# A change to a kernel

A Trainium2 kernel in raw Bass. Each change is traced through the code before it is run; then its result is given, and at the end why.

## The inputs

From the reference program:

~~~python
kernel_name = 'mk_vit_tower_d1_tok_img1024_r4_d382f7'
~~~

The reference program's inputs, by name, type and shape:

~~~text
x: float32 [16, 3, 96, 96]
L0_tok_W: float32 [256, 768]
L0_tok_b: float32 [256]
L0_attn_ln1_w: float32 [256]
L0_attn_ln1_b: float32 [256]
L0_attn_ln2_w: float32 [256]
L0_attn_ln2_b: float32 [256]
L0_attn_att_tmk: float32 [1, 1, 256]
L0_attn_att_tmv: float32 [1, 1, 256]
L0_attn_att_tmr: float32 [1, 1, 256]
L0_attn_time_decay: float32 [256]
L0_attn_time_first: float32 [256]
L0_attn_Wk: float32 [256, 256]
L0_attn_Wv: float32 [256, 256]
L0_attn_Wr: float32 [256, 256]
L0_attn_Wo: float32 [256, 256]
L0_attn_ffn_tmk: float32 [1, 1, 256]
L0_attn_ffn_tmr: float32 [1, 1, 256]
L0_attn_Wkey: float32 [1024, 256]
L0_attn_Wrec: float32 [256, 256]
L0_attn_Wval: float32 [256, 1024]
L0_ffn_w_gate: float32 [768, 256]
L0_ffn_w_up: float32 [768, 256]
L0_ffn_w_down: float32 [256, 768]
~~~

## The kernel

This version passes the check below. Parts that the changes do not touch are left out, as marked.

~~~python
import concourse.bass as bass
from concourse import mybir
from contextlib import ExitStack
P = 128
D = 256
FB = D // P
IMGS, TOK = 16, 36
NT = IMGS * TOK
PATCH = 3 * 16 * 16
PK = PATCH // P
WARM = 12
WARM2, WARM3 = 6, 10
WARM4, WARM5 = 8, 14
PIECES = 3
CH = 2
CI = IMGS // CH
CT = NT // CH
TP = TOK + 1
PW = CI * TP
HK = 1024 // P
FF = 768
FK = FF // P
QB = 32
NQB = FF * D // P // QB
LN_EPS = 1e-5
NEG = -1e38
RND = 1.5 * 2.0 ** 23
WTOP = 1024.0
QMAX = 32767.0
TINY = 1e-12
VECS = ["L0_tok_b", "L0_attn_ln1_w", "L0_attn_ln1_b", "L0_attn_ln2_w", "L0_attn_ln2_b", "L0_attn_att_tmk",
        "L0_attn_att_tmv", "L0_attn_att_tmr", "L0_attn_time_decay", "L0_attn_time_first", "L0_attn_ffn_tmk",
        "L0_attn_ffn_tmr"]
def build(nc, patches_d, vecs_d, wtok_d, wk_d, wv_d, wr_d, wo_d, wrec_d, wkey_d, wval_d, wgate_d, wup_d,
# ... lines 35 to 37 left out
    ALU = mybir.AluOpType
    ACT = mybir.ActivationFunctionType
    AX = mybir.AxisListType
    ctx = ExitStack()
    with ctx:
        def sb(name, *shape, dtype=fp32):
            return ctx.enter_context(nc.sbuf_tensor(name, list(shape), dtype))
        def sem(name):
            return ctx.enter_context(nc.semaphore(name))
        front = sb("front", P, PK * (NT + D))
        patches = front[:, 0:PK * NT].rearrange("p (c k t) -> p c k t", c=CH, k=PK)
        wtok = front[:, PK * NT:PK * (NT + D)].rearrange("p (k n) -> p k n", k=PK)
# ... lines 50 to 59 left out
        tok_b, ln1_w, ln1_b, ln2_w, ln2_b, tmk, tmv, tmr, decay, first, ftmk, ftmr = (
            vecs[:, i, :] for i in range(len(VECS)))
# ... lines 62 to 73 left out
        dev = sb("dev", P, FB, NT)
# ... lines 75 to 77 left out
        hn = sb("hn", P, FB, IMGS, TP)
        dm = sb("dm", P, FB, NT)
        xk, xv, xr = (sb(n, P, FB, NT) for n in ("xk", "xv", "xr"))
        PT = FB * IMGS * TP
        arena = sb("arena", P, 12 * PT)
        def padded(i, n=1):
            return arena[:, i * PT:(i + n) * PT].rearrange("p (b i t) -> p b i t", i=IMGS, t=TP)
# ... lines 85 to 90 left out
        def plain(i):
            return arena[:, i * PT:i * PT + FB * NT].rearrange("p (b t) -> p b t", t=NT)
# ... lines 93 to 96 left out
        tmp = sb("tmp", P, FB, NT)
        def big(i):
            return arena[:, i * FK * NT:(i + 1) * FK * NT].rearrange("p (k t) -> p k t", t=NT)
        gate, up, sig = big(0), big(1), big(2)
        def half(t, n, dtype):
            w = FK * NT // 2
            return t[:, n * w:(n + 1) * w].bitcast(dtype).rearrange("p (k t) -> p k t", t=NT)
# ... lines 104 to 118 left out
        ps = ctx.enter_context(nc.psum_tensor("ps", [P, 8, 512], fp32))
# ... lines 120 to 122 left out
        dma = {n: sem(n) for n in names}
# ... lines 124 to 129 left out
        (tok_done, mean_done, var_done, k_done, v_done, r_done, o_done, rec_done, key_done, val_done) = (
            sem(n) for n in ("tok_done", "mean_done", "var_done", "k_done", "v_done", "r_done", "o_done",
                             "rec_done", "key_done", "val_done"))
        gate_done, up_done, down_done = sem("gate_done"), sem("up_done"), sem("down_done")
        h_ready, dev_ready, sq_ready, ln_ready, rstd_ready = (
            sem(n) for n in ("h_ready", "dev_ready", "sq_ready", "ln_ready", "rstd_ready"))
        norm_ready, x0_ready, hn_ready, dm_ready, mix_ready = (
            sem(n) for n in ("norm_ready", "x0_ready", "hn_ready", "dm_ready", "mix_ready"))
        kp_ready, v_ready, z_ready, abs_ready, ea_ready = (
            sem(n) for n in ("kp_ready", "v_ready", "z_ready", "abs_ready", "ea_ready"))
# ... lines 140 to 158 left out
        tq_ready, uq_ready, prod_ready, oq_ready, ohi_ready, olo_ready, out_sc_ready, out_ready = (
            sem(n) for n in ("tq_ready", "uq_ready", "prod_ready", "oq_ready", "ohi_ready", "olo_ready",
                             "out_sc_ready", "out_ready"))
        def cols(t, c):
            return t[:, :, c * CT:(c + 1) * CT]
        def imgs(t, c, b=None):
            t = cols(t, c) if b is None else t[:, b, c * CT:(c + 1) * CT]
            return t.rearrange("p b (i t) -> p b i t" if b is None else "p (i t) -> p i t", t=TOK)
        def now(t, c, b=None):
            s = slice(c * CI, (c + 1) * CI)
            return t[:, :, s, 1:TP] if b is None else t[:, b, s, 1:TP]
        def before(t, c, b=None):
            s = slice(c * CI, (c + 1) * CI)
            return t[:, :, s, 0:TOK] if b is None else t[:, b, s, 0:TOK]
        def run(t, c, b):
            return t[:, b, c * CI:(c + 1) * CI, :].rearrange("p i t -> p (i t)")
        def bank(n, count=1):
            return ps[:, n, 0:CT] if count == 1 else ps[:, n:n + count, 0:CT]
        def bank_imgs(n):
            return ps[:, n:n + 2, 0:CT].rearrange("p b (i t) -> p b i t", t=TOK)
        def twice(ap):
            return ap.unsqueeze(1).to_broadcast([P, FB, CT])
        TOKB, MEAN1, VAR1 = (0, 2), (4, 5), (6, 7)
        KB, VB, RB = (0, 6), (2, 0), (4, 2)
        WTB = (0, 1, 0, 1, 0, 1, 0, 1, 2)
        OB, MEAN2, VAR2, RECB, KEYB, VALB = (6, 0), (2, 0), (3, 1), (4, 0), (2, 3), (6, 4)
        MEAN3, VAR3 = (6, 2), (7, 3)
        MEAN, VAR = (MEAN1, MEAN2, MEAN3), (VAR1, VAR2, VAR3)
        MXT, TOPB = 6, 7
        block = ctx.enter_context(nc.Block())
        @block.sync
        def _(sp):
            for j in range(PIECES):
                s = slice(j * PK // PIECES, (j + 1) * PK // PIECES)
                sp.dma_start(wtok[:, s, :], wtok_d[:, s, :]).then_inc(dma["in_wtok%d" % j], 16)
                sp.dma_start(patches[:, 0, s, :], patches_d[:, 0, s, :]).then_inc(dma["in_patch0_%d" % j], 16)
            sp.dma_start(patches[:, 1, :, :], patches_d[:, 1, :, :]).then_inc(dma["in_patch1"], 16)
            sp.dma_start(wk[:, :, :], wk_d).then_inc(dma["in_wk"], 16)
            sp.dma_start(wv[:, :, :], wv_d).then_inc(dma["in_wv"], 16)
            sp.dma_start(wr[:, :, :], wr_d).then_inc(dma["in_wr"], 16)
            sp.dma_start(wo[:, :, :], wo_d).then_inc(dma["in_wo"], 16)
            sp.dma_start(wrec[:, :, :], wrec_d).then_inc(dma["in_wrec"], 16)
            sp.dma_start(wkey[:, :, :], wkey_d).then_inc(dma["in_wkey"], 16)
            sp.dma_start(wval[:, :, :], wval_d).then_inc(dma["in_wval"], 16)
            for i, w in enumerate((wgate_d, wup_d, wdown_d)):
                sp.dma_start(ffn_raw[:, i, :], w).then_inc(dma["in_ffn%d" % i], 16)
            for c in range(CH):
                for m in range(FB):
                    sp.wait_ge(out_ready, FB * c + m + 1)
                    sp.dma_start(out_d[:, m, c * CT:(c + 1) * CT], x0[:, m, c * CT:(c + 1) * CT])\
                        .then_inc(dma["stored"], 16)
            sp.wait_ge(dma["stored"], 16 * CH * FB)
        @block.gpsimd
        def _(pool):
# ... lines 213 to 218 left out
            pool.affine_select(out=ident[:, :], in_=ident[:, :], compare_op=ALU.not_equal, fill=1.0, base=0,
                               pattern=[[-1, P]], channel_multiplier=1).then_inc(ident_ready, 1)
            pool.memset(hn[:, :, :, 0:1], 0.0).then_inc(const_ready, 1)
            pool.memset(kp[:, :, :, 0:1], NEG).then_inc(const_ready, 1)
            for j in (0, 1):
# ... lines 224 to 226 left out
            def divide(i):
                w3 = ffn_raw[:, i, :].rearrange("p (n q) -> p n q", q=QB)
                pool.wait_ge(binv_ready, i + 1)
                pool.tensor_tensor(w3, w3, binv[:, i, :].unsqueeze(2).to_broadcast([P, NQB, QB]),
                                   ALU.mult).then_inc(wdiv_ready, 1)
            def rescale(i):
                w3 = ffn_raw[:, i, :].rearrange("p (n q) -> p n q", q=QB)
                pool.wait_ge(wround_ready, i + 1)
                pool.wait_ge(brel_ready, i + 1)
                pool.tensor_tensor(w3, w3, bmax[:, i, :].unsqueeze(2).to_broadcast([P, NQB, QB]),
                                   ALU.mult).then_inc(wq_ready, 1)
            def bonus(c):
                pool.wait_ge(exp23_ready, c + 1)
                pool.wait_ge(v_ready, c + 1)
                pool.tensor_tensor(imgs(tmp, c), now(ex[3], c), imgs(v, c), ALU.mult).then_inc(n2_ready, 1)
            def outer_norm(c):
                pool.wait_ge(rstd_ready, c + 1)
                pool.tensor_tensor(cols(x0, c), cols(dev, c), twice(lnr[:, c, 0, :]), ALU.mult)\
                    .then_inc(x0_ready, 1)
            def bring(c):
                pool.wait_ge(exp01_ready, c + 1)
                pool.wait_ge(v_ready, c + 1)
                pool.tensor_tensor(now(ev, c), now(ex[1], c), imgs(v, c), ALU.mult).then_inc(ev_ready, 1)
            def numerator(c):
                pool.wait_ge(n2_ready, c + 1)
                pool.wait_ge(part_ready, 2 * c + 2)
                pool.tensor_tensor(cols(num, c), cols(num, c), cols(tmp, c), ALU.add).then_inc(num_ready, 1)
# ... lines 254 to 261 left out
            def hx(c):
                pool.wait_ge(x1_ready, c + 1)
                pool.tensor_tensor(cols(h, c), cols(h, c), cols(x0, c), ALU.add).then_inc(hx_ready, 1)
            def squares(c):
                for m in range(HK):
                    pool.wait_ge(relu_ready, HK * c + m + 1)
                    t = hidden[:, m, c * CT:(c + 1) * CT]
                    pool.tensor_tensor(t, t, t, ALU.mult).then_inc(hid_ready, 1)
            hx(0)
            divide(0)
# ... lines 272 to 284 left out
        def _(act):
            act.dma_start(vecs[:, :, :], vecs_d).then_inc(dma["in_vecs"], 16)
            act.preload_act_table_set("natural_log_exp_and_others")
            act.wait_ge(dma["in_vecs"], 16)
            act.activation(wneg[:, :], decay, ACT.Exp).then_inc(wneg_ready, 1)
            act.wait_ge(const_ready, 4)
            def embed(c, b):
                act.wait_ge(tok_done, FB * c + b + 1)
                act.activation(h[:, b, c * CT:(c + 1) * CT], bank(TOKB[c] + b), ACT.Identity,
                               bias=tok_b[:, b:b + 1]).then_inc(h_ready, 1)
            def square(n, c):
                act.wait_ge(dev_ready, CH * n + c + 1)
                act.activation(cols(sq, c), cols(dev, c), ACT.Square).then_inc(sq_ready, 1)
            def rstd(n, c):
                act.wait_ge(var_done, CH * n + c + 1)
                t = lnr[:, c, 0, :]
                act.activation(t, bank(VAR[n][c]), ACT.Ln, bias=eps1[:, :]).then_inc(ln_ready, 1)
                if n == 0:
                    act.activation(lnr[:, c, 1, :], bank(VAR[n][c]), ACT.Ln, bias=eps2[:, :],
                                   scale=1.0 + LN_EPS).then_inc(ln_ready, 1)
                    t = lnr[:, c, :, :]
                    act.wait_ge(ln_ready, 2 * (c + 1))
                else:
                    act.wait_ge(ln_ready, 2 * CH + CH * (n - 1) + c + 1)
                act.activation(t, t, ACT.Exp, scale=-0.5).then_inc(rstd_ready, 1)
            def affine(n, c):
                act.wait_ge(norm_ready, CH * n + c + 1)
                for b in range(FB):
                    w, o = ((ln1_w, ln1_b), (ln2_w, ln2_b))[n]
                    act.activation(now(hn, c, b), imgs(tmp if n == 0 else dev, c, b), ACT.Identity, bias=o[:, b:b + 1],
                                   scale=w[:, b:b + 1]).then_inc(hn_ready, 1)
            def key_out(c):
                act.wait_ge(k_done, c + 1)
                act.activation(now(kp, c), bank_imgs(KB[c]), ACT.Copy).then_inc(kp_ready, 1)
            def value_out(c):
                act.wait_ge(v_done, c + 1)
                act.activation(cols(v, c), bank(VB[c], 2), ACT.Copy).then_inc(v_ready, 1)
            def receptance_out(c):
                act.wait_ge(r_done, c + 1)
                act.activation(cols(z, c), bank(RB[c], 2), ACT.Copy).then_inc(z_ready, 1)
                act.activation(cols(ea, c), bank(RB[c], 2), ACT.Abs).then_inc(abs_ready, 1)
                act.wait_ge(abs_ready, c + 1)
                act.activation(cols(ea, c), cols(ea, c), ACT.Exp, scale=-1.0).then_inc(ea_ready, 1)
            def exps01(c):
                act.wait_ge(arg01_ready, c + 1)
                act.activation(now(ex01, c), now(ex01, c), ACT.Exp).then_inc(exp01_ready, 1)
            def exps23(c):
                act.wait_ge(diff_ready, FB * (c + 1))
                act.activation(now(ex[2], c), now(ex[3], c), ACT.Relu).then_inc(arg2_ready, 1)
                act.wait_ge(arg2_ready, c + 1)
                act.activation(now(ex[3], c), now(ex[3], c), ACT.Relu, scale=-1.0).then_inc(arg3_ready, 1)
                act.wait_ge(arg3_ready, c + 1)
                act.activation(now(ex23, c), now(ex23, c), ACT.Exp, scale=-1.0).then_inc(exp23_ready, 1)
            def lnden(c):
                act.wait_ge(scaled_ready, c + 1)
                act.activation(cols(den, c), cols(den, c), ACT.Ln).then_inc(lnden_ready, 1)
            def quot(c):
                act.wait_ge(logq_ready, c + 1)
                act.activation(cols(den, c), cols(den, c), ACT.Exp).then_inc(quot_ready, 1)
            def weights_out(g0, g1):
                flat = ffn_hi[:, :, :].rearrange("p a b -> p (a b)")
                for g in range(g0, g1):
                    act.wait_ge(wt_done, g + 1)
                    act.activation(flat[:, g * 512:(g + 1) * 512], ps[:, WTB[g], :], ACT.Copy)\
                        .then_inc(wt_hi_ready, 1)
            def soft(c):
                act.wait_ge(rec_done, c + 1)
                act.wait_ge(logq_ready, c + 1)
                act.wait_ge(scaled_ready, c + 1)
                act.activation(cols(z, c), bank(RECB[c], 2), ACT.Copy).then_inc(z_ready, 1)
                act.activation(cols(ea, c), bank(RECB[c], 2), ACT.Abs).then_inc(abs_ready, 1)
                act.wait_ge(abs_ready, CH + c + 1)
                act.activation(cols(ea, c), cols(ea, c), ACT.Exp, scale=-1.0).then_inc(ea_ready, 1)
                act.wait_ge(ea_ready, CH + c + 1)
                act.activation(cols(ea, c), cols(ea, c), ACT.Ln, bias=1.0).then_inc(soft_ready, 1)
            def recsig(c):
                act.wait_ge(logsig_ready, c + 1)
                act.activation(cols(ea, c), cols(ea, c), ACT.Exp).then_inc(recsig_ready, 1)
            def relu(c, m):
                act.wait_ge(key_done, HK * c + m + 1)
                if c == 0 and m == 0:
                    act.wait_ge(tok_done, FB * CH)
                act.activation(hidden[:, m, c * CT:(c + 1) * CT], bank(KEYB[m % 2]), ACT.Relu)\
                    .then_inc(relu_ready, 1)
            embed(0, 0)
            embed(0, 1)
            square(0, 0)
            embed(1, 0)
            rstd(0, 0)
            affine(0, 0)
            embed(1, 1)
            square(0, 1)
            key_out(0)
            rstd(0, 1)
            value_out(0)
            exps01(0)
            affine(0, 1)
            exps23(0)
            receptance_out(0)
            key_out(1)
            lnden(0)
            quot(0)
            value_out(1)
            receptance_out(1)
            exps01(1)
            exps23(1)
            square(1, 0)
            rstd(1, 0)
            lnden(1)
            affine(1, 0)
            quot(1)
            soft(0)
            for m in range(4):
                relu(0, m)
            square(1, 1)
            recsig(0)
            relu(0, 4)
            relu(0, 5)
            rstd(1, 1)
            relu(0, 6)
            affine(1, 1)
            relu(0, 7)
            soft(1)
            relu(1, 0)
            recsig(1)
            for m in range(1, 4):
                relu(1, m)
            square(2, 0)
            for m in range(4, 6):
                relu(1, m)
            rstd(2, 0)
            for m in range(6, HK):
                relu(1, m)
# ... lines 418 to 423 left out
            def evacuate(dst, i, done, ready, m):
                for c in range(CH):
                    act.wait_ge(done, CH * m + c + 1)
                    act.activation(dst[:, m, c * CT:(c + 1) * CT], bank((CH * m + c) % 6), ACT.Copy,
                                   scale=wrow[:, i, m:m + 1]).then_inc(ready, 1)
            def to_int(dst, src, i, m, ready):
                act.activation(dst[:, m, :], src[:, m, :], ACT.Copy, scale=fac[:, i:i + 1]).then_inc(ready, 1)
            act.wait_ge(wrow_ready, 3 * 2)
            for m in range(FK):
# ... lines 433 to 451 left out
        def _(dve):
            def round_weights(i):
                dve.wait_ge(dma["in_ffn%d" % i], 16)
                w3 = ffn_raw[:, i, :].rearrange("p (n q) -> p n q", q=QB)
                dve.tensor_reduce(bmax[:, i, :], w3, AX.X, ALU.max, apply_absolute_value=True)\
                    .then_inc(bmax_ready, 1)
                dve.wait_ge(bmax_ready, i + 1)
                dve.tensor_scalar(bmax[:, i, :], bmax[:, i, :], 1.0 / 7.0, TINY, ALU.mult, ALU.max)\
                    .then_inc(bscale_ready, 1)
                dve.wait_ge(bscale_ready, i + 1)
                dve.reciprocal(binv[:, i, :], bmax[:, i, :]).then_inc(binv_ready, 1)
            def row_scales(i):
                blocks = FK if i < 2 else FB
                s3 = bmax[:, i, :].rearrange("p (m n) -> p m n", m=blocks)
                dve.tensor_reduce(wrow[:, i, 0:blocks], s3, AX.X, ALU.max).then_inc(wrow_ready, 1)
                dve.wait_ge(wrow_ready, 2 * i + 1)
                dve.reciprocal(wrinv[:, i, 0:blocks], wrow[:, i, 0:blocks]).then_inc(wrinv_ready, 1)
                dve.wait_ge(wrinv_ready, i + 1)
                dve.scalar_tensor_tensor(s3, s3, WTOP, wrinv[:, i, 0:blocks].unsqueeze(2)
                                         .to_broadcast([P, blocks, NQB // blocks]), ALU.mult, ALU.mult)\
                    .then_inc(brel_ready, 1)
                dve.tensor_scalar(wrow[:, i, 0:blocks], wrow[:, i, 0:blocks], 1.0 / WTOP, None, ALU.mult)\
                    .then_inc(wrow_ready, 1)
            def weights_low(g0, g1):
                flat, low = (t[:, :, :].rearrange("p a b -> p (a b)") for t in (ffn_hi, ffn_lo))
                for g in range(g0, g1):
                    s = slice(g * 512, (g + 1) * 512)
                    dve.wait_ge(wt_hi_ready, g + 1)
                    dve.tensor_tensor(low[:, s], ps[:, WTB[g], :], flat[:, s], ALU.subtract)\
                        .then_inc(wt_lo_ready, 1)
            def round_weights2(i):
                dve.wait_ge(wdiv_ready, i + 1)
                dve.tensor_scalar(ffn_raw[:, i, :], ffn_raw[:, i, :], RND, RND, ALU.add, ALU.subtract)\
                    .then_inc(wround_ready, 1)
            def deviation(n, c):
                src = x0 if n == 1 else h
                dve.wait_ge(mean_done, CH * n + c + 1)
                dve.tensor_tensor(cols(dev, c), cols(src, c), twice(bank(MEAN[n][c])), ALU.subtract)\
                    .then_inc(dev_ready, 1)
            def normalise(n, c):
                dve.wait_ge(rstd_ready, CH * n + c + 1)
                dst = tmp if n == 0 else dev
                dve.tensor_tensor(cols(dst, c), cols(dev, c), twice(lnr[:, c, 1 if n == 0 else 0, :]), ALU.mult)\
                    .then_inc(norm_ready, 1)
            def shift(n, c):
                dve.wait_ge(hn_ready, FB * (CH * n + c + 1))
                if n == 1:
                    dve.wait_ge(rw_ready, c + 1)
                dve.tensor_tensor(imgs(dm, c), now(hn, c), before(hn, c), ALU.subtract).then_inc(dm_ready, 1)
            def mix(n, c, j):
                dve.wait_ge(dm_ready, CH * n + c + 1)
                dst, m = (((xk, tmk), (xv, tmv), (xr, tmr)) if n == 0 else ((xr, ftmr), (xk, ftmk)))[j]
                for b in range(FB):
                    dve.scalar_tensor_tensor(imgs(dst, c, b), imgs(dm, c, b), m[:, b:b + 1],
                                             before(hn, c, b), ALU.mult, ALU.add).then_inc(mix_ready, 1)
            def maxima(c):
                dve.wait_ge(kp_ready, c + 1)
                for b in range(FB):
                    dve.tensor_tensor_scan(run(pp, c, b), wseg[:, b, :, :].rearrange("p i t -> p (i t)"),
                                           run(kp, c, b), NEG, ALU.add, ALU.max).then_inc(pp_ready, 1)
            def exponents(c):
                dve.wait_ge(pp_ready, FB * (c + 1))
                for b in range(FB):
                    dve.scalar_tensor_tensor(now(ex[0], c, b), before(pp, c, b), wneg[:, b:b + 1],
                                             now(pp, c, b), ALU.add, ALU.subtract)
                dve.tensor_tensor(now(ex[1], c), now(kp, c), now(pp, c), ALU.subtract).then_inc(arg01_ready, 1)
            def bonus_exponents(c):
                for b in range(FB):
                    dve.scalar_tensor_tensor(now(ex[3], c, b), now(kp, c, b), first[:, b:b + 1],
                                             before(pp, c, b), ALU.add, ALU.subtract).then_inc(diff_ready, 1)
            def weight_state(c):
                dve.wait_ge(exp01_ready, c + 1)
                for b in range(FB):
                    dve.tensor_tensor_scan(run(bb, c, b), run(ex[0], c, b), run(ex[1], c, b), 0.0,
                                           ALU.mult, ALU.add).then_inc(state_ready, 1)
            def value_state(c):
                dve.wait_ge(ev_ready, c + 1)
                for b in range(FB):
                    dve.tensor_tensor_scan(run(aa, c, b), run(ex[0], c, b), run(ev, c, b), 0.0,
                                           ALU.mult, ALU.add).then_inc(state_ready, 1)
            def fraction(c):
                dve.wait_ge(exp23_ready, c + 1)
                dve.wait_ge(state_ready, 2 * FB * (c + 1))
                dve.tensor_tensor(imgs(den, c), now(ex[2], c), before(bb, c), ALU.mult).then_inc(part_ready, 1)
                dve.tensor_tensor(imgs(num, c), now(ex[2], c), before(aa, c), ALU.mult).then_inc(part_ready, 1)
                dve.wait_ge(part_ready, 2 * c + 1)
                dve.tensor_tensor(imgs(den, c), imgs(den, c), now(ex[3], c), ALU.add).then_inc(frac_ready, 1)
                dve.wait_ge(frac_ready, c + 1)
                dve.wait_ge(ea_ready, c + 1)
                dve.scalar_tensor_tensor(cols(den, c), cols(ea, c), 1.0, cols(den, c), ALU.add, ALU.mult)\
                    .then_inc(scaled_ready, 1)
            def logq(c):
                dve.wait_ge(lnden_ready, c + 1)
                dve.scalar_tensor_tensor(cols(den, c), cols(z, c), 0.0, cols(den, c), ALU.min, ALU.subtract)\
                    .then_inc(logq_ready, 1)
            def rwkv(c):
                dve.wait_ge(quot_ready, c + 1)
                dve.wait_ge(num_ready, c + 1)
                dve.tensor_tensor(cols(xk, c), cols(num, c), cols(den, c), ALU.mult).then_inc(rw_ready, 1)
            def residual(c):
                dve.wait_ge(o_done, c + 1)
                dve.tensor_tensor(cols(x0, c), cols(x0, c), bank(OB[c], 2), ALU.add).then_inc(x1_ready, 1)
            def logsig(c):
                dve.wait_ge(soft_ready, c + 1)
                dve.scalar_tensor_tensor(cols(ea, c), cols(z, c), 0.0, cols(ea, c), ALU.min, ALU.subtract)\
                    .then_inc(logsig_ready, 1)
            def channel_out(c):
                dve.wait_ge(recsig_ready, c + 1)
                dve.wait_ge(hx_ready, c + 1)
                s = slice(c * CT, (c + 1) * CT)
                for b in range(FB):
                    dve.wait_ge(val_done, FB * c + b + 1)
                    dve.tensor_tensor(xv[:, b, s], ea[:, b, s], bank(VALB[c] + b), ALU.mult)\
                        .then_inc(gated_ready, 1)
                    dve.wait_ge(gated_ready, FB * c + b + 1)
                    dve.tensor_tensor(h[:, b, s], h[:, b, s], xv[:, b, s], ALU.add).then_inc(h2_ready, 1)
            dve.wait_ge(wneg_ready, 1)
            dve.tensor_scalar(wneg[:, :], wneg[:, :], -1.0, None, ALU.mult).then_inc(wneg_ready, 1)
            dve.wait_ge(wneg_ready, 2)
            dve.memset(wseg[:, :, :, 1:TP], 0.0).then_inc(wseg_ready, 1)
            dve.wait_ge(wseg_ready, 1)
            for b in range(FB):
                dve.tensor_scalar(wseg[:, b, :, 1:TP], wseg[:, b, :, 1:TP], wneg[:, b:b + 1], None, ALU.add)\
                    .then_inc(wseg_ready, 1)
            dve.wait_ge(wseg_ready, 1 + FB)
            deviation(0, 0)
            normalise(0, 0)
            dve.wait_ge(const_ready, 10)
            shift(0, 0)
            mix(0, 0, 0)
            deviation(0, 1)
            mix(0, 0, 1)
            mix(0, 0, 2)
            maxima(0)
            exponents(0)
            bonus_exponents(0)
            normalise(0, 1)
            weight_state(0)
            shift(0, 1)
            mix(0, 1, 0)
            value_state(0)
            mix(0, 1, 1)
            mix(0, 1, 2)
            fraction(0)
            maxima(1)
            logq(0)
            exponents(1)
            rwkv(0)
            bonus_exponents(1)
            weight_state(1)
            residual(0)
            value_state(1)
            deviation(1, 0)
            fraction(1)
            normalise(1, 0)
            logq(1)
            shift(1, 0)
            mix(1, 0, 0)
            mix(1, 0, 1)
            rwkv(1)
            round_weights(0)
            logsig(0)
            round_weights(1)
            row_scales(0)
            residual(1)
            round_weights2(0)
            deviation(1, 1)
            row_scales(1)
            round_weights2(1)
            normalise(1, 1)
            shift(1, 1)
            mix(1, 1, 0)
            mix(1, 1, 1)
            round_weights(2)
            row_scales(2)
            round_weights2(2)
            channel_out(0)
            logsig(1)
            deviation(2, 0)
            normalise(2, 0)
            dve.wait_ge(norm_ready, 2 * CH + 1)
            dve.tensor_reduce(mx[:, 0, 0:1], cols(dev, 0), AX.XY, ALU.max, apply_absolute_value=True)\
                .then_inc(mx_ready, 1)
# ... lines 635 to 638 left out
            normalise(2, 1)
            dve.wait_ge(norm_ready, 2 * CH + 2)
            dve.tensor_reduce(mx[:, 0, 1:2], cols(dev, 1), AX.XY, ALU.max, apply_absolute_value=True)\
                .then_inc(mx_ready, 1)
            def reduce_max(i, count, ready, seen):
                dve.wait_ge(ready, seen)
                dve.tensor_reduce(mx1[:, i:i + 1], mx[:, i, 0:count], AX.X, ALU.max).then_inc(mx1_ready, 1)
            def core_max(i):
                dve.wait_ge(mxt_done, i + 1)
                dve.tensor_reduce(top[0:1, i:i + 1], ps[0:1, MXT, 0:P], AX.X, ALU.max).then_inc(top_ready, 1)
            steps = [0]
            def small(ins):
                steps[0] += 1
                ins.then_inc(scale_step, 1)
                dve.wait_ge(scale_step, steps[0])
            def scale(i, one):
                dve.wait_ge(topb_done, i + 1)
                if one is None:
                    small(dve.tensor_scalar(sc[:, i:i + 1], ps[:, TOPB, 0:1], 1.0 / QMAX, TINY, ALU.mult, ALU.max))
                    dve.reciprocal(fac[:, i:i + 1], sc[:, i:i + 1]).then_inc(scale_ready, 1)
                    return
                small(dve.tensor_scalar(sc[:, i:i + 1], ps[:, TOPB, 0:1], one[1], TINY, ALU.mult, ALU.max))
                small(dve.reciprocal(isc[:, i:i + 1], sc[:, i:i + 1]))
                dve.tensor_scalar(fac[:, i:i + 1], isc[:, i:i + 1], one[0], None, ALU.mult).then_inc(scale_ready, 1)
            def worth(i, a, b):
                small(dve.tensor_scalar(raw[:, i:i + 1], a, b, None, ALU.mult))
                small(dve.tensor_scalar(unit[:, i:i + 1], raw[:, i:i + 1], 1.0 / QMAX, None, ALU.mult))
                return raw[:, i:i + 1], unit[:, i:i + 1]
# ... lines 667 to 671 left out
            for c in range(CH):
                dve.tensor_scalar(cols(x_q, c), cols(dev, c), fac[:, 0:1], None, ALU.mult).then_inc(xq_ready, 1)
                dve.wait_ge(xq_ready, c + 1)
                dve.tensor_copy(cols(x_hi, c), cols(x_q, c)).then_inc(xhi_ready, 1)
                dve.wait_ge(xhi_ready, c + 1)
                dve.tensor_tensor(cols(x_lo, c), cols(x_q, c), cols(x_hi, c), ALU.subtract).then_inc(xlo_ready, 1)
            for m in range(FK):
                dve.wait_ge(gate_ready, CH * (m + 1))
# ... lines 680 to 710 left out
            for m in range(FK + 1):
                if m < FK:
                    dve.wait_ge(uq_ready, m + 1)
                    dve.wait_ge(tq_ready, m + 1)
                    dve.tensor_tensor(up[:, m, :], silu_q[:, m, :], up_q[:, m, :], ALU.mult).then_inc(prod_ready, 1)
                if m == 0:
                    by_prod = worth(4, sc[:, 2:3], sc[:, 3:4])
# ... lines 718 to 725 left out
            scale(4, by_prod)
            dve.tensor_scalar(out_sc[:, :], wrow[:, 2, 0:FB], sc[:, 4:5], None, ALU.mult).then_inc(out_sc_ready, 1)
            weights_low(8, 9)
            for m in range(FK):
# ... lines 730 to 735 left out
            for c in range(CH):
                for m in range(FB):
                    dve.wait_ge(down_done, FB * c + m + 1)
                    s = slice(c * CT, (c + 1) * CT)
                    dve.scalar_tensor_tensor(x0[:, m, s], bank(FB * c + m), out_sc[:, m:m + 1], h[:, m, s],
                                             ALU.mult, ALU.add).then_inc(out_ready, 1)
        @block.tensor
        def _(pe):
            def product(dst, w, src, m, c, blocks, rhs=None):
                for k in range(blocks):
                    r = src[:, k, c * CT:(c + 1) * CT] if rhs is None else rhs(k)
                    last = pe.matmul(dst, w[:, k, m * P:(m + 1) * P], r, start=(k == 0), stop=(k == blocks - 1))
                return last
            def embed(c, m):
                for k in range(PK):
                    if c == 0 and m == 0 and k * PIECES % PK == 0:
                        pe.wait_ge(dma["in_wtok%d" % (k * PIECES // PK)], 16)
                        pe.wait_ge(dma["in_patch0_%d" % (k * PIECES // PK)], 16)
                    if c == 1 and m == 0 and k == 0:
                        pe.wait_ge(dma["in_patch1"], 16)
                    last = pe.matmul(bank(TOKB[c] + m), wtok[:, k, m * P:(m + 1) * P], patches[:, c, k, :],
                                     start=(k == 0), stop=(k == PK - 1))
                last.then_inc(tok_done, 1)
            def spread(dst, src, c):
                for k in range(FB):
                    last = pe.matmul(dst, mean_w[:, :], src[:, k, c * CT:(c + 1) * CT], start=(k == 0),
                                     stop=(k == FB - 1))
                return last
            def project(w, src, banks, done, c):
                for m in range(FB):
                    last = product(bank(banks[c] + m), w, src, m, c, FB)
                last.then_inc(done, 1)
            def key_head(c):
                if c == 0:
                    pe.wait_ge(dma["in_wk"], 16)
                    pe.wait_ge(h_ready, FB * CH)
                else:
                    pe.wait_ge(ln_ready, 2 * CH)
                pe.wait_ge(mix_ready, 3 * FB * c + FB)
                project(wk, xk, KB, k_done, c)
            def value_head(c):
                if c == 0:
                    pe.wait_ge(dma["in_wv"], 16)
                else:
                    pe.wait_ge(kp_ready, 1)
                pe.wait_ge(mix_ready, 3 * FB * c + 2 * FB)
                project(wv, xv, VB, v_done, c)
            def receptance_head(c):
                if c == 0:
                    pe.wait_ge(dma["in_wr"], 16)
                    pe.wait_ge(dev_ready, CH)
                else:
                    pe.wait_ge(v_ready, 1)
                pe.wait_ge(mix_ready, 3 * FB * (c + 1))
                project(wr, xr, RB, r_done, c)
            def weights(g0, g1):
                for g in range(g0, g1):
                    i = g // 3
                    pe.wait_ge(wq_ready, i + 1)
                    if g == 0:
                        pe.wait_ge(ident_ready, 1)
                        pe.wait_ge(z_ready, 2 * CH)
                        pe.wait_ge(abs_ready, 2 * CH)
                    if 2 <= g < 8:
                        pe.wait_ge(wt_lo_ready, g - 1)
                    kb, mb = (FB, FK) if i < 2 else (FK, FB)
                    for j in range(4):
                        k, m = divmod(4 * (g % 3) + j, mb)
                        last = pe.transpose(ps[:, WTB[g], j * P:(j + 1) * P],
                                            ffn_raw[:, i, (m * kb + k) * P:(m * kb + k + 1) * P], ident[:, :])
                    last.then_inc(wt_done, 1)
            def wkv_out(c):
                if c == 0:
                    pe.wait_ge(dma["in_wo"], 16)
                pe.wait_ge(kp_ready, CH)
                pe.wait_ge(v_ready, CH)
                pe.wait_ge(rw_ready, c + 1)
                project(wo, xk, OB, o_done, c)
            def warm(count, b):
                for _ in range(count):
                    pe.matmul(ps[:, b, 0:P], mean_w[:, :], mean_w[:, :], start=True, stop=True)
            def mean1(c):
                pe.wait_ge(h_ready, FB * (c + 1))
                spread(bank(MEAN1[c]), h, c).then_inc(mean_done, 1)
            def var1(c):
                pe.wait_ge(sq_ready, c + 1)
                spread(bank(VAR1[c]), sq, c).then_inc(var_done, 1)
            pe.wait_ge(const_ready, 1)
            warm(WARM, 7)
            embed(0, 0)
            embed(0, 1)
            mean1(0)
            embed(1, 0)
            var1(0)
            embed(1, 1)
            mean1(1)
            key_head(0)
            var1(1)
            value_head(0)
            receptance_head(0)
            key_head(1)
            value_head(1)
            receptance_head(1)
            def mean2(c):
                pe.wait_ge(x1_ready, c + 1)
                if c == 0:
                    pe.wait_ge(z_ready, CH)
                    pe.wait_ge(abs_ready, CH)
                spread(bank(MEAN2[c]), x0, c).then_inc(mean_done, 1)
            def var2(c):
                pe.wait_ge(sq_ready, CH + c + 1)
                spread(bank(VAR2[c]), sq, c).then_inc(var_done, 1)
            def receptance(c):
                if c == 0:
                    pe.wait_ge(dma["in_wrec"], 16)
                    pe.wait_ge(z_ready, 1)
                    pe.wait_ge(abs_ready, 1)
                else:
                    pe.wait_ge(dev_ready, CH + 2)
                    pe.wait_ge(ln_ready, 3 * CH)
                pe.wait_ge(mix_ready, 3 * FB * CH + 2 * FB * c + FB)
                project(wrec, xr, RECB, rec_done, c)
            def keys(c, m0, m1):
                if (c, m0) == (0, 0):
                    pe.wait_ge(dma["in_wkey"], 16)
                    pe.wait_ge(dev_ready, CH + 1)
                    pe.wait_ge(ln_ready, 2 * CH + 1)
                pe.wait_ge(mix_ready, 3 * FB * CH + 2 * FB * (c + 1))
                for m in range(m0, m1):
                    n = HK * c + m
                    if n >= 2:
                        pe.wait_ge(relu_ready, n - 1)
                    product(bank(KEYB[m % 2]), wkey, xk, m, c, FB).then_inc(key_done, 1)
            def values(c):
                if c == 0:
                    pe.wait_ge(dma["in_wval"], 16)
                else:
                    pe.wait_ge(z_ready, CH + 1)
                    pe.wait_ge(abs_ready, CH + 1)
                for m in range(FB):
                    for k in range(HK):
                        if m == 0:
                            pe.wait_ge(hid_ready, HK * c + k + 1)
                        last = pe.matmul(bank(VALB[c] + m), wval[:, k, m * P:(m + 1) * P],
                                         hidden[:, k, c * CT:(c + 1) * CT], start=(k == 0), stop=(k == HK - 1))
                    last.then_inc(val_done, 1)
            def mean3(c):
                pe.wait_ge(h2_ready, FB * (c + 1))
                if c == 1:
                    pe.wait_ge(relu_ready, HK * CH)
                spread(bank(MEAN3[c]), h, c).then_inc(mean_done, 1)
            def var3(c):
                pe.wait_ge(sq_ready, 2 * CH + c + 1)
                spread(bank(VAR3[c]), sq, c).then_inc(var_done, 1)
            wkv_out(0)
            pe.wait_ge(z_ready, 1)
            pe.wait_ge(abs_ready, 1)
            warm(WARM2, 5)
            mean2(0)
            warm(WARM2, 5)
            var2(0)
            warm(WARM3, 5)
            receptance(0)
            keys(0, 0, 2)
            wkv_out(1)
            keys(0, 2, 4)
            mean2(1)
            keys(0, 4, 6)
            var2(1)
            keys(0, 6, HK)
            values(0)
            receptance(1)
            keys(1, 0, 4)
            mean3(0)
# ... lines 910 to 918 left out
            def spread_max(i):
                pe.wait_ge(mx1_ready, i + 1)
                if i == 0:
                    pe.wait_ge(dev_ready, 3 * CH)
                    pe.wait_ge(ln_ready, 4 * CH)
                    pe.wait_ge(const_ready, 2)
                else:
                    pe.wait_ge(scale_ready, i)
                pe.transpose(ps[0:1, MXT, 0:P], mx1[:, i:i + 1], ident[:, :]).then_inc(mxt_done, 1)
                pe.wait_ge(top_ready, i + 1)
                pe.matmul(ps[:, TOPB, 0:1], ones_row[0:1, :], top[0:1, i:i + 1], start=True, stop=True)\
                    .then_inc(topb_done, 1)
            def split_product(dst, w, hi, lo, k, m, c, start, stop):
                ws, cs = slice(m * P, (m + 1) * P), slice(c * CT, (c + 1) * CT)
                pe.matmul(dst, w[0][:, k, ws], hi[:, k, cs], start=start, stop=False)
                pe.matmul(dst, w[0][:, k, ws], lo[:, k, cs], start=False, stop=False)
                return pe.matmul(dst, w[1][:, k, ws], hi[:, k, cs], start=False, stop=stop)
            def expand(w, done, ready, before_ready):
                for m in range(FK):
                    for c in range(CH):
# ... lines 939 to 945 left out
                        for k in range(FB):
                            last = split_product(bank(n % 6), w, x_hi, x_lo, k, m, c, k == 0, k == FB - 1)
                        last.then_inc(done, 1)
            spread_max(0)
            warm(WARM4, 5)
# ... lines 951 to 970 left out
def kernel(**inputs):
# ... lines 972 to 974 left out
    def inner(w):
        return w.reshape(-1, P, w.shape[1]).transpose(1, 0, 2)
    def outer(w):
        return w.reshape(-1, P, w.shape[1]).transpose(1, 0, 2).reshape(P, -1)
# ... lines 979 to 992 left out
    for name, a in arrays.items():
        feeds[name + "_dram"] = np.ascontiguousarray(a)
        args.append(nc.dram_tensor(name + "_dram", a.shape, mybir.dt.float32, kind="ExternalInput").ap())
    out = nc.dram_tensor("out_dram", (P, FB, NT), mybir.dt.float32, kind="ExternalOutput").ap()
# ... lines 997 to 1001 left out
~~~

## The check

Each version is built for the chip and then run in the instruction-level simulator with its race detector on. The run must end, and the outputs must be finite and agree with the reference within bounds. A version can fail by a data race, a semaphore race, a deadlock, NaN or inf, wrong values, a read of memory that it has not written, or a refusal by the build. The simulator fills memory that was never written with NaN and refuses most reads of bytes that still belong to an earlier tile.

## Change 1, to the kernel above

~~~diff
--- before.py
+++ after.py
@@ -8,8 +8,8 @@
 NT = IMGS * TOK
 PATCH = 3 * 16 * 16
 PK = PATCH // P
-WARM = 12
-WARM2, WARM3 = 6, 10
+WARM = 5
+WARM2 = 10
 WARM4, WARM5 = 8, 14
 PIECES = 3
 CH = 2
@@ -181,7 +181,7 @@
         TOKB, MEAN1, VAR1 = (0, 2), (4, 5), (6, 7)
         KB, VB, RB = (0, 6), (2, 0), (4, 2)
         WTB = (0, 1, 0, 1, 0, 1, 0, 1, 2)
-        OB, MEAN2, VAR2, RECB, KEYB, VALB = (6, 0), (2, 0), (3, 1), (4, 0), (2, 3), (6, 4)
+        OB, MEAN2, VAR2, RECB, KEYB, VALB = (4, 0), (6, 0), (7, 1), (4, 0), (2, 3), (6, 4)
         MEAN3, VAR3 = (6, 2), (7, 3)
         MEAN, VAR = (MEAN1, MEAN2, MEAN3), (VAR1, VAR2, VAR3)
         MXT, TOPB = 6, 7
@@ -307,12 +307,6 @@
                 else:
                     act.wait_ge(ln_ready, 2 * CH + CH * (n - 1) + c + 1)
                 act.activation(t, t, ACT.Exp, scale=-0.5).then_inc(rstd_ready, 1)
-            def affine(n, c):
-                act.wait_ge(norm_ready, CH * n + c + 1)
-                for b in range(FB):
-                    w, o = ((ln1_w, ln1_b), (ln2_w, ln2_b))[n]
-                    act.activation(now(hn, c, b), imgs(tmp if n == 0 else dev, c, b), ACT.Identity, bias=o[:, b:b + 1],
-                                   scale=w[:, b:b + 1]).then_inc(hn_ready, 1)
             def key_out(c):
                 act.wait_ge(k_done, c + 1)
                 act.activation(now(kp, c), bank_imgs(KB[c]), ACT.Copy).then_inc(kp_ready, 1)
@@ -321,10 +315,10 @@
                 act.activation(cols(v, c), bank(VB[c], 2), ACT.Copy).then_inc(v_ready, 1)
             def receptance_out(c):
                 act.wait_ge(r_done, c + 1)
-                act.activation(cols(z, c), bank(RB[c], 2), ACT.Copy).then_inc(z_ready, 1)
                 act.activation(cols(ea, c), bank(RB[c], 2), ACT.Abs).then_inc(abs_ready, 1)
                 act.wait_ge(abs_ready, c + 1)
                 act.activation(cols(ea, c), cols(ea, c), ACT.Exp, scale=-1.0).then_inc(ea_ready, 1)
+                act.activation(cols(z, c), bank(RB[c], 2), ACT.Copy).then_inc(z_ready, 1)
             def exps01(c):
                 act.wait_ge(arg01_ready, c + 1)
                 act.activation(now(ex01, c), now(ex01, c), ACT.Exp).then_inc(exp01_ready, 1)
@@ -371,27 +365,24 @@
             square(0, 0)
             embed(1, 0)
             rstd(0, 0)
-            affine(0, 0)
             embed(1, 1)
             square(0, 1)
             key_out(0)
             rstd(0, 1)
             value_out(0)
             exps01(0)
-            affine(0, 1)
             exps23(0)
             receptance_out(0)
-            key_out(1)
             lnden(0)
             quot(0)
+            key_out(1)
             value_out(1)
+            exps01(1)
             receptance_out(1)
-            exps01(1)
             exps23(1)
             square(1, 0)
             rstd(1, 0)
             lnden(1)
-            affine(1, 0)
             quot(1)
             soft(0)
             for m in range(4):
@@ -402,7 +393,6 @@
             relu(0, 5)
             rstd(1, 1)
             relu(0, 6)
-            affine(1, 1)
             relu(0, 7)
             soft(1)
             relu(1, 0)
@@ -493,6 +483,12 @@
                 dst = tmp if n == 0 else dev
                 dve.tensor_tensor(cols(dst, c), cols(dev, c), twice(lnr[:, c, 1 if n == 0 else 0, :]), ALU.mult)\
                     .then_inc(norm_ready, 1)
+            def affine(n, c):
+                dve.wait_ge(norm_ready, CH * n + c + 1)
+                for b in range(FB):
+                    w, o = ((ln1_w, ln1_b), (ln2_w, ln2_b))[n]
+                    dve.tensor_scalar(now(hn, c, b), imgs(tmp if n == 0 else dev, c, b), w[:, b:b + 1], o[:, b:b + 1],
+                                      ALU.mult, ALU.add).then_inc(hn_ready, 1)
             def shift(n, c):
                 dve.wait_ge(hn_ready, FB * (CH * n + c + 1))
                 if n == 1:
@@ -542,6 +538,7 @@
                     .then_inc(scaled_ready, 1)
             def logq(c):
                 dve.wait_ge(lnden_ready, c + 1)
+                dve.wait_ge(z_ready, c + 1)
                 dve.scalar_tensor_tensor(cols(den, c), cols(z, c), 0.0, cols(den, c), ALU.min, ALU.subtract)\
                     .then_inc(logq_ready, 1)
             def rwkv(c):
@@ -577,6 +574,7 @@
             deviation(0, 0)
             normalise(0, 0)
             dve.wait_ge(const_ready, 10)
+            affine(0, 0)
             shift(0, 0)
             mix(0, 0, 0)
             deviation(0, 1)
@@ -587,27 +585,29 @@
             bonus_exponents(0)
             normalise(0, 1)
             weight_state(0)
+            affine(0, 1)
+            value_state(0)
+            fraction(0)
             shift(0, 1)
+            logq(0)
             mix(0, 1, 0)
-            value_state(0)
+            rwkv(0)
             mix(0, 1, 1)
             mix(0, 1, 2)
-            fraction(0)
             maxima(1)
-            logq(0)
             exponents(1)
-            rwkv(0)
+            residual(0)
             bonus_exponents(1)
+            deviation(1, 0)
             weight_state(1)
-            residual(0)
             value_state(1)
-            deviation(1, 0)
             fraction(1)
             normalise(1, 0)
-            logq(1)
+            affine(1, 0)
             shift(1, 0)
             mix(1, 0, 0)
             mix(1, 0, 1)
+            logq(1)
             rwkv(1)
             round_weights(0)
             logsig(0)
@@ -619,6 +619,7 @@
             row_scales(1)
             round_weights2(1)
             normalise(1, 1)
+            affine(1, 1)
             shift(1, 1)
             mix(1, 1, 0)
             mix(1, 1, 1)
@@ -746,16 +747,24 @@
                     r = src[:, k, c * CT:(c + 1) * CT] if rhs is None else rhs(k)
                     last = pe.matmul(dst, w[:, k, m * P:(m + 1) * P], r, start=(k == 0), stop=(k == blocks - 1))
                 return last
-            def embed(c, m):
+            def embed_first():
                 for k in range(PK):
-                    if c == 0 and m == 0 and k * PIECES % PK == 0:
+                    if k * PIECES % PK == 0:
                         pe.wait_ge(dma["in_wtok%d" % (k * PIECES // PK)], 16)
                         pe.wait_ge(dma["in_patch0_%d" % (k * PIECES // PK)], 16)
-                    if c == 1 and m == 0 and k == 0:
-                        pe.wait_ge(dma["in_patch1"], 16)
+                    for m in range(FB):
+                        last = pe.matmul(bank(TOKB[0] + m), wtok[:, k, m * P:(m + 1) * P], patches[:, 0, k, :],
+                                         start=(k == 0), stop=(k == PK - 1))
+                        if k == PK - 1:
+                            last.then_inc(tok_done, 1)
+            def embed(c, m, k0, k1):
+                if (c, m, k0) == (1, 0, 0):
+                    pe.wait_ge(dma["in_patch1"], 16)
+                for k in range(k0, k1):
                     last = pe.matmul(bank(TOKB[c] + m), wtok[:, k, m * P:(m + 1) * P], patches[:, c, k, :],
                                      start=(k == 0), stop=(k == PK - 1))
-                last.then_inc(tok_done, 1)
+                if k1 == PK:
+                    last.then_inc(tok_done, 1)
             def spread(dst, src, c):
                 for k in range(FB):
                     last = pe.matmul(dst, mean_w[:, :], src[:, k, c * CT:(c + 1) * CT], start=(k == 0),
@@ -807,8 +816,10 @@
             def wkv_out(c):
                 if c == 0:
                     pe.wait_ge(dma["in_wo"], 16)
-                pe.wait_ge(kp_ready, CH)
-                pe.wait_ge(v_ready, CH)
+                    pe.wait_ge(z_ready, 1)
+                    pe.wait_ge(abs_ready, 1)
+                else:
+                    pe.wait_ge(v_ready, CH)
                 pe.wait_ge(rw_ready, c + 1)
                 project(wo, xk, OB, o_done, c)
             def warm(count, b):
@@ -822,25 +833,24 @@
                 spread(bank(VAR1[c]), sq, c).then_inc(var_done, 1)
             pe.wait_ge(const_ready, 1)
             warm(WARM, 7)
-            embed(0, 0)
-            embed(0, 1)
+            embed_first()
             mean1(0)
-            embed(1, 0)
+            embed(1, 0, 0, 4)
             var1(0)
-            embed(1, 1)
+            embed(1, 0, 4, PK)
+            embed(1, 1, 0, PK)
             mean1(1)
             key_head(0)
             var1(1)
             value_head(0)
             receptance_head(0)
             key_head(1)
+            wkv_out(0)
             value_head(1)
-            receptance_head(1)
             def mean2(c):
                 pe.wait_ge(x1_ready, c + 1)
                 if c == 0:
-                    pe.wait_ge(z_ready, CH)
-                    pe.wait_ge(abs_ready, CH)
+                    pe.wait_ge(kp_ready, CH)
                 spread(bank(MEAN2[c]), x0, c).then_inc(mean_done, 1)
             def var2(c):
                 pe.wait_ge(sq_ready, CH + c + 1)
@@ -848,8 +858,6 @@
             def receptance(c):
                 if c == 0:
                     pe.wait_ge(dma["in_wrec"], 16)
-                    pe.wait_ge(z_ready, 1)
-                    pe.wait_ge(abs_ready, 1)
                 else:
                     pe.wait_ge(dev_ready, CH + 2)
                     pe.wait_ge(ln_ready, 3 * CH)
@@ -858,8 +866,8 @@
             def keys(c, m0, m1):
                 if (c, m0) == (0, 0):
                     pe.wait_ge(dma["in_wkey"], 16)
-                    pe.wait_ge(dev_ready, CH + 1)
-                    pe.wait_ge(ln_ready, 2 * CH + 1)
+                    pe.wait_ge(z_ready, CH)
+                    pe.wait_ge(abs_ready, CH)
                 pe.wait_ge(mix_ready, 3 * FB * CH + 2 * FB * (c + 1))
                 for m in range(m0, m1):
                     n = HK * c + m
@@ -869,6 +877,8 @@
             def values(c):
                 if c == 0:
                     pe.wait_ge(dma["in_wval"], 16)
+                    pe.wait_ge(dev_ready, CH + 1)
+                    pe.wait_ge(ln_ready, 2 * CH + 1)
                 else:
                     pe.wait_ge(z_ready, CH + 1)
                     pe.wait_ge(abs_ready, CH + 1)
@@ -887,14 +897,11 @@
             def var3(c):
                 pe.wait_ge(sq_ready, 2 * CH + c + 1)
                 spread(bank(VAR3[c]), sq, c).then_inc(var_done, 1)
-            wkv_out(0)
-            pe.wait_ge(z_ready, 1)
-            pe.wait_ge(abs_ready, 1)
-            warm(WARM2, 5)
             mean2(0)
-            warm(WARM2, 5)
+            receptance_head(1)
             var2(0)
-            warm(WARM3, 5)
+            pe.wait_ge(v_ready, CH)
+            warm(WARM2, 1)
             receptance(0)
             keys(0, 0, 2)
             wkv_out(1)
~~~

### Trace

1. Hunks in order.
 - Constants: WARM 12 to 5, WARM2 6 to 10, WARM3 removed.
 - Banks: OB[0] 6 to 4, MEAN2[0] 2 to 6, VAR2[0] 3 to 7.
 - `affine` moves from ScalarE to VectorE: hn, tmp/dev, vecs, hn_ready.
 - `receptance_out`: the copy into z comes last.
 - ScalarE order: key_out(1) after quot(0), exps01(1) before receptance_out(1).
 - `logq` gains a wait on z_ready.
 - VectorE order: fraction(0) before shift(0,1), residual(0) and deviation(1,0) earlier, logq(1) later.
 - TensorE: `embed_first` interleaves banks 0 and 1; embed(1,0) is split; wkv_out(0) comes before value_head(1), receptance_head(1) after mean2(0); waits change in wkv_out, mean2, receptance, keys and values; one warm goes to bank 1.

2. Names. Both printed uses of WARM3 disappear with it. Whether a left-out TensorE line uses it cannot be read. Both printed `embed` calls with two arguments become calls with four.

3. `embed_first`: PK = 6, PIECES = 3, so DMA waits come at k = 0, 2, 4 for pieces 0, 1, 2. Banks 0 and 1 hold two open accumulation groups. The Trainium skill's PSUM page says a first matmul clears bits only over its own 2 KiB bank, so neither group disturbs the other. At k = 5 tok_done becomes 1, then 2. embed(1,0,0,4) waits in_patch1 and starts bank 2; var1(0) writes bank 6; embed(1,0,4,6) continues bank 2 with start false. tok_done reaches 3, then 4 from embed(1,1).

4. Does each new TensorE bank write wait for the last reader?
 - key_head(0), banks 0,1, and value_head(0), banks 2,3: h_ready 4 covers the four embed reads.
 - receptance_head(0), banks 4,5: dev_ready 2 covers the MEAN1 reads.
 - key_head(1), banks 6,7: ln_ready 4 covers both Ln reads of each VAR1 bank.
 - wkv_out(0), banks 4,5: z_ready 1 and abs_ready 1 cover both ScalarE reads.
 - value_head(1), banks 0,1: kp_ready 1 covers key_out(0).
 - mean2(0), bank 6, and var2(0), bank 7: `pe.wait_ge(kp_ready, CH)` covers key_out(1).
 - receptance_head(1), banks 2,3: v_ready 1.
 - warm in bank 1: v_ready 2 covers value_out(1).
 - receptance(0), banks 4,5: residual(0) read them; x1_ready 1 was met in mean2(0).
 - keys(0), banks 2,3: z_ready 2 and abs_ready 2 cover receptance_out(1).
 - wkv_out(1), banks 0,1: v_ready 2, after the warm on the same queue.
 - mean2(1), var2(1), banks 0,1: x1_ready 2.
 - values(0), banks 6,7: dev_ready 3 and ln_ready 5; rstd(1,0) makes the fifth ln_ready increment.
 - receptance(1), banks 0,1: dev_ready 4, ln_ready 6.
 - values(1), banks 4,5: z_ready 3 and abs_ready 3 come from soft(0).
 No bank is left uncovered.

5. `affine` operands: fp32 SBUF input [P,8,36], strided SBUF output, two [P,1] pointer scalars of one dtype, which the Trainium skill's VectorE page requires. Who orders vecs? ScalarE waits in_vecs before incrementing wneg_ready, and VectorE waits wneg_ready 1 at its start. hn column 0 comes from GpSimd; `dve.wait_ge(const_ready, 10)` stands before affine(0,0).

6. Same-engine reads around `affine`: it waits norm_ready 1, 2, 3, 4 in program order. hn_ready then runs 2, 4, 6, 8, and shift asks exactly these. dm_ready and mix_ready follow: mix(0,0,*) ends at 6, (0,1,*) at 8, 10, 12, then (1,0,0) 14 and (1,0,1) 16. key_head(1) wants 8, value_head(1) 10, receptance_head(1) 12, receptance(0) 14, keys(0) 16. All agree.

7. tmp is rewritten by GpSimd bonus(c) after exp23_ready c+1. That follows diff_ready from bonus_exponents(c). affine(0,0) precedes bonus_exponents(0), and affine(0,1) precedes bonus_exponents(1). Ordered.

8. Could moving z last let a reader see old z? logq now waits z_ready c+1. soft(0) overwrites z after logq_ready 1 and ea after scaled_ready 1. abs_ready and ea_ready counts still run 1, 2, then 3, 4 in soft.

9. xk, xr and dev reuse. rwkv(0) overwrites xk half 0 after maxima(0) met kp_ready 1, so key_head(0) has read it; rwkv(1) likewise through maxima(1). mix(1,0,1) writes xk half 0 after residual(0) met o_done 1. mix(1,0,0) writes xr half 0 after fraction(0) met ea_ready 1. mix(1,1,0) follows fraction(1).
 deviation(1,0) overwrites dev half 0, which outer_norm(0) reads on GpSimd. rwkv(0) waits num_ready 1; residual(0) in the passing code reads x0 under that same handoff, so outer_norm(0) lies before numerator(0) on that queue, whose calls are left out. rstd(1,0) rewriting lnr follows the same chain.

10. Deadlock, first half. fraction(0) now precedes shift(0,1). It needs ea_ready 1 from receptance_head(0), which needs mix_ready 6 and dev_ready 2, both earlier; TensorE's var1(1) before it needs only sq_ready 2. state_ready 4 needs ev_ready 1, from exp01_ready 1 and v_ready 1. lnden(0) then logq(0) then quot(0) pass. key_head(1) needs mix(0,1,0), before rwkv(0). TensorE then holds at wkv_out(0) for rw_ready 1, needing quot_ready 1 and num_ready 1.
 numerator(0) needs part_ready 2. If bring(1) stood ahead of numerator(0) on GpSimd, v_ready 2 would sit behind wkv_out(0) and a cycle would form. Those call lines are left out; no printed line shows that order.

11. Deadlock, second half. value_head(1) runs after wkv_out(0). VectorE maxima(1) gets kp_ready 2 from key_out(1), which ScalarE issues after quot(0). exponents(1) and residual(0) follow, freeing mean2(0) and receptance_head(1). exps01(1) needs only arg01_ready 2. receptance_out(1) gets r_done 2, exps23(1) gets diff_ready 4. deviation(1,0) gives dev_ready 3 before weight_state(1), so square(1,0), var2(0) and rstd(1,0) advance. fraction(1) has ea_ready 2. normalise(1,0), affine, shift and mix precede logq(1); lnden(1) needs scaled_ready 2 only. quot(1) and rwkv(1) follow, then soft(0). wkv_out(1), keys(0,2,4), mean2(1) and square(1,1) keep their former dependence. No printed cycle.

12. hidden's first write waits tok_done 4, still reached once. The arena's aliases are partly left out, as are expand and kernel; no printed access contradicts them.

13. Weighing. No printed line gives a fault. The riskiest new access is wkv_out(0) writing banks 4 and 5 directly after receptance_out(0); `pe.wait_ge(z_ready, 1)` with `pe.wait_ge(abs_ready, 1)` closes it. A remaining doubt is the unseen GpSimd order, which would show as a hang. The version is expected to pass.

Verdict before the run: it passes the check (chance of passing: 86 in 100).

### Result

The version passed the check.

## Why change 1 passed

A near version deadlocked:

~~~text
DeadlockException: Deadlock detected!
simulate(): machine quiescent with 33 timeline(s) still parked — deadlock:
  core 0 I-109: parked on SemWait { wait: SyncWait { sync_type: semaphore, id: 169, ant_name: Some("exp01_ready"), wait_mode: sem_ge_imm, wait_value: Some(2), wait_reg: None }, receive_overhead_ns: 8 }
  core 0 I-227: parked on SemWait { wait: SyncWait { sync_type: semaphore, id: 139, ant_name: Some("k_done"), wait_mode: sem_ge_imm, wait_value: Some(2), wait_reg: None }, receive_overhead_ns: 8 }
[cut]
~~~

From that version to this one:

~~~diff
--- before.py
+++ after.py
@@ -374,7 +374,7 @@
             exps23(0)
             receptance_out(0)
-            key_out(1)
             lnden(0)
             quot(0)
+            key_out(1)
             value_out(1)
             exps01(1)
~~~

The tightest place is ScalarE's order around `key_out(1)`. On VectorE `logq(0)` now stands before `mix(0, 1, 0)`. `logq(0)` waits lnden_ready 1, which `lnden(0)` gives. `key_out(1)` waits k_done 2, and `key_head(1)` cannot start before mix_ready 8, which `mix(0, 1, 0)` completes. With `lnden(0)` and `quot(0)` ahead of `key_out(1)`, ScalarE serves VectorE first and the chain ends.

The near version put `key_out(1)` ahead of `lnden(0)`. That closes a ring: `key_out(1)` waits for `key_head(1)`, that for `mix(0, 1, 0)`, which sits behind `logq(0)`, which needs `lnden(0)`, queued behind `key_out(1)`. I-227, parked on k_done 2, matches `key_out(1)`. I-109, parked on exp01_ready 2, is a follower, likely `bring(1)` on GpSimd, since `exps01(1)` is queued behind the block.

The kernel before the change also had `key_out(1)` before `lnden(0)`, but there `mix(0, 1, 0)` preceded both `fraction(0)` and `logq(0)`.

The deciding rule, that each engine meets its own waits in program order, comes from the code's queues; the Trainium skill states strict FIFO for ScalarE and VectorE, and the message agrees. A chip was not run.

The trace in hindsight. The forecast was right. Steps 10 and 11 decided it: "lnden(0) then logq(0) then quot(0) pass" and "key_out(1), which ScalarE issues after quot(0)". They walk the right order but never name the ring that the old position would close.

Step 2 is false: "Both printed `embed` calls with two arguments" counts two, yet TensorE had four; two became `embed_first()` and two became three four-argument calls. Also in step 2, "Both printed uses of WARM3" are one definition and one call. Step 11's "keep their former dependence" is wrong for `wkv_out(1)`, which lost `pe.wait_ge(kp_ready, CH)`.

Steps 9 and 10 rested on the left-out GpSimd calls; the pass settles step 10's doubt about `bring(1)` ahead of `numerator(0)`.

To carry over. When a change moves a wait earlier on one engine's queue, as `logq(0)` before `mix(0, 1, 0)`, check that the engine which answers it has no earlier wait depending on work now queued behind it.
